# A change to a kernel

A Trainium2 kernel in raw Bass. Each change is traced through the code before it is run; then its result is given, and at the end why.

## The inputs

From the reference program:

~~~python
kernel_name = 'mk_decoder_postln_d1_seqx_r8_e5c724'
~~~

The reference program's inputs, by name, type and shape:

~~~text
x: float32 [32, 64, 128]
ctx_1024: float32 [32, 64, 128]
mask_BxS2_bf1: bool [32, 64]
L0_attn_Wq: float32 [128, 1024]
L0_attn_Wk: float32 [128, 1024]
L0_attn_Wv: float32 [128, 1024]
L0_attn_Wo: float32 [1024, 128]
L0_attn_rel_bias: float32 [32, 16]
L0_xattn_W_q: float32 [128, 128]
L0_xattn_b_q: float32 [128]
L0_xattn_W_k: float32 [128, 128]
L0_xattn_b_k: float32 [128]
L0_xattn_W_v: float32 [128, 128]
L0_xattn_b_v: float32 [128]
L0_xattn_W_o: float32 [128, 128]
L0_xattn_b_o: float32 [128]
L0_ffn_Wp1: float32 [128, 128]
L0_ffn_bp1: float32 [128]
L0_ffn_Wp2: float32 [128, 8]
L0_ffn_bp2: float32 [8]
L0_ffn_W1: float32 [8, 128, 256]
L0_ffn_b1: float32 [8, 256]
L0_ffn_W2: float32 [8, 256, 128]
L0_ffn_b2: float32 [8, 128]
L0_ffn_Wo: float32 [128, 128]
L0_ffn_bo: float32 [128]
~~~

## The kernel

This version passes the check below. Parts that the changes do not touch are left out, as marked.

~~~python
from contextlib import ExitStack
import numpy as np
import concourse.bass as bass
from concourse import mybir
F32 = mybir.dt.float32
F32R = mybir.dt.float32r
I32 = mybir.dt.int32
U32 = mybir.dt.uint32
U8 = mybir.dt.uint8
ALU = mybir.AluOpType
ACT = mybir.ActivationFunctionType
AX = mybir.AxisListType.X
B, S, D = 32, 64, 128
TOK = B * S
P = 128
NT = TOK // P
NP = NT // 2
PT = 2 * P
H, HD = 16, 64
J = H // 2
XD = D // H
BUCKETS, MAX_DIST = 32, 128
NREL = 2 * S - 1
E, F = 8, 256
FC = F // P
EPS = 1e-5
NEG = float(np.finfo(np.float32).max) / 2
VW = 2 * XD + 1
WSEL = 2 * F + FC + D
O_W2, O_B1, O_B2 = F, 2 * F, 2 * F + FC
WS = 4
NR = NT // WS
GROUPS = ((0, B - 2), (B - 2, 2))
def need(eng, sem, value):
    if isinstance(value, int) and value <= 0:
        return
    eng.wait_ge(sem, value)
def apart(eng, sem):
    eng.sem_inc(sem, 1)
def build(nc, din, out_dram):
    with ExitStack() as ctx:
        def sb(name, shape, dt=F32):
            return ctx.enter_context(nc.sbuf_tensor(name, shape, dt))
        def sem(name):
            return ctx.enter_context(nc.semaphore(name))
        SC = ctx.enter_context(nc.psum_tensor("SC", [P, 2, 512], F32))
        TR = ctx.enter_context(nc.psum_tensor("TR", [P, 2, 512], F32))
        AV = ctx.enter_context(nc.psum_tensor("AV", [P, 2, 512], F32))
        G = ctx.enter_context(nc.psum_tensor("G", [P, 2, 512], F32))
        def y_bank(u):
            return G[:, u, :] if u < 2 else AV[:, u % 2, :]
        def v_bank(u):
            return AV[:, u % 2, :]
        def w2_bank(n):
            return (TR[:, 0, :], TR[:, 1, :], AV[:, 1, :], SC[:, 0, :])[n]
        def b2_bank(n):
            return (SC[:, 1, :], AV[:, 1, :])[n]
        ident = sb("ident", [P, P])
        causal = sb("causal", [P, P])
        window = sb("window", [P, P])
# ... lines 61 to 66 left out
        bias = sb("bias", [P, J, S])
# ... lines 68 to 82 left out
        wp1 = sb("wp1", [D, P])
        bp1 = sb("bp1", [P, 1])
        wp2 = sb("wp2", [P, E])
        bp2 = sb("bp2", [B, E])
        w12 = sb("w12", [P, E * WSEL])
        w12v = w12[:, :].rearrange("p (e w) -> p e w", e=E)
        fwo = sb("fwo", [P, D])
        fbo = sb("fbo", [P, D])
        b2t = sb("b2t", [P, E])
# ... lines 92 to 97 left out
        Y = sb("Y", [P, 2, J, PT])
        V = sb("V", [P, 2, H * HD])
# ... lines 100 to 111 left out
        s2 = sb("s2", [P, J, 2, S])
# ... lines 113 to 116 left out
        z2, x2s = sb("z2", [P, D]), sb("x2s", [P, D])
# ... lines 118 to 123 left out
        x2t = sb("x2t", [P, TOK])
# ... lines 125 to 127 left out
        w2t = Y[:, :, :, :].rearrange("p a j t -> p (a j t)")[:, 0:E * F].rearrange("p (e f) -> p e f", e=E)
        wsel = sb("wsel", [P, WS, 2, WSEL])
        ht = sb("ht", [P, 2, 2, FC, S])
        gp = sb("gp", [P, B])
        lg, pe_, pr = (sb(n, [B, E]) for n in ("lg", "pexp", "prob"))
        lm, ls, lr = (sb(n, [B, 1]) for n in ("lm", "ls", "lr"))
        pm8 = sb("pm8", [B, 8])
        ix8 = sb("ix8", [B, 8], U32)
        ixf = sb("ixf", [B, 1])
        sel = sb("sel", [1, B], I32)
        scratch = nc.dram_tensor("rel_scratch", (H, S, NREL), F32).ap()
        names = """wait_apart c_ident c_table c_small c_m c_v c_wo c_x c_rel c_relst c_bias c_mask c_ffn c_w2t
# ... lines 140 to 142 left out
            z1_ok st1_ok mv1_ok ve1_ok rs1_ok x1_ok x1b_ok x1t_ps x1t_sb q_ps qpad_ok
            s2_ps s2_in s2_mx s2_sub s2_exp pt2_ps pt2_sb pv2_ps corr_ok den_ok rc2_ok on_ok ot_ps ot_sb wox_ps
            z2_ok st2_ok mv2_ok ve2_ok rs2_ok x2_ok x2_keep x2t_ps x2t_sb
            w2_ps w2_sb b2_ps b2_sb hid_ps hid_sb lg_ps lg_sb lm_ok pexp_ok ls_ok lr_ok prob_ok pm_ok ix_ok ixf_ok ixt_ps sel_ok
            wsel0_ok wsel1_ok h_ps h_sb f_ps y3_ok st3_ok mv3_ok ve3_ok rs3_ok out_ok out_st""".split()
        s = {n: sem(n) for n in names}
        block = ctx.enter_context(nc.Block())
# ... lines 150 to 197 left out
        def _(act):
            A = nc.scalar.activation
# ... lines 200 to 210 left out
            def y_out(q, u):
                act.wait_ge(s["y_ps"], 8 * q + u + 1)
                A(Y[:, :, u, :], y_bank(u).rearrange("p (a t) -> p a t", a=2), ACT.Copy).then_inc(s["y_sb"], 1)
            def v_out(q, u):
                act.wait_ge(s["v_ps"], 4 * q + u + 1)
                A(V[:, u // 2, (u % 2) * 512:(u % 2) * 512 + 512], v_bank(u), ACT.Copy).then_inc(s["v_sb"], 1)
# ... lines 217 to 220 left out
            def exp1(t, hh):
                act.wait_ge(s["s1_sub"], 2 * t + hh + 1)
                A(s1[:, 4 * hh:4 * hh + 4], s1[:, 4 * hh:4 * hh + 4], ACT.Exp).then_inc(s["s1_exp"], 1)
            def exp2(t, hh):
                act.wait_ge(s["s2_sub"], 2 * t + hh + 1)
                A(s2[:, 4 * hh:4 * hh + 4], s2[:, 4 * hh:4 * hh + 4], ACT.Exp).then_inc(s["s2_exp"], 1)
            def pt2_out(t):
                for hh in range(2):
                    act.wait_ge(s["pt2_ps"], 2 * t + hh + 1)
                    A(pt2[:, 4 * hh:4 * hh + 4, :], G[:, hh, :].rearrange("p (j n) -> p j n", j=4), ACT.Copy
                      ).then_inc(s["pt2_sb"], 1)
            def ot_out(t):
                act.wait_ge(s["ot_ps"], t + 1)
                A(ot[:, :], G[:, 1, 0:P], ACT.Copy).then_inc(s["ot_sb"], 1)
            def step(t, odd, prev=True, nxt=True, fill=True, q=None):
                if fill and not odd:
                    split_hi(q + 1)
                for hh in range(2):
# ... lines 239 to 251 left out
                      ).then_inc(s["at_sb"], 1)
                if prev:
                    pt2_out(t - 1)
                if nxt:
                    exp1(t + 1, 0)
                    exp1(t + 1, 1)
                act.wait_ge(s["x1t_ps"], t + 1)
                A(x1t[:, :], TR[:, 1, 0:P], ACT.Copy).then_inc(s["x1t_sb"], 1)
                if fill:
                    for f in range(2):
                        y_out(q + 1, 2 + f) if not odd else v_out(q + 1, f)
                if prev:
                    ot_out(t - 1)
                if fill:
                    for f in range(2, 4):
                        y_out(q + 1, 2 + f) if not odd else v_out(q + 1, f)
                    if not odd:
                        y_out(q + 1, 6)
                        y_out(q + 1, 7)
                if nxt:
                    kt_out(t + 1)
                if prev:
                    act.wait_ge(s["x2t_ps"], t)
                    A(x2t[:, bass.ds((t - 1) * P, P)], AV[:, 0, 0:P], ACT.Copy).then_inc(s["x2t_sb"], 1)
            act.wait_ge(s["rel_ps"], 1)
            A(rel[:, :], SC[0:H, 0, 0:NREL], ACT.Copy).then_inc(s["rel_sb"], 1)
            act.wait_ge(s["rel_sb"], 1)
            act.dma_start(scratch, rel[:, :].unsqueeze(1).broadcast_to([H, S, NREL])).then_inc(s["c_relst"], 16)
            split_hi(0)
            for n in range(4):
# ... lines 282 to 307 left out
                step(2 * q, False, q=q)
                step(2 * q + 1, True, q=q)
            step(NT - 2, False, fill=False)
            step(NT - 1, True, fill=False, nxt=False)
            def route_gelu(g):
                n = GROUPS[g][1]
                act.wait_ge(s["hid_ps"], g + 1)
                A(gp[:, 0:n], AV[:, 0, 0:n], ACT.Gelu, bias=bp1[:, 0:1]).then_inc(s["hid_sb"], 1)
                nc.scalar.preload_act_table(ACT.Exp)
            def route_exp(g):
                n = GROUPS[g][1]
                act.wait_ge(s["lm_ok"], g + 1)
                A(pe_[0:n, :], lg[0:n, :], ACT.Exp, bias=lm[0:n, 0:1]).then_inc(s["pexp_ok"], 1)
                nc.scalar.preload_act_table(ACT.Gelu)
            exp2(NT - 1, 0)
            exp2(NT - 1, 1)
            nc.scalar.preload_act_table(ACT.Gelu)
            pt2_out(NT - 1)
            route_gelu(0)
            ot_out(NT - 1)
            route_exp(0)
            def gelus(t, w):
                c = w % 2
                act.wait_ge(s["h_ps"], t + 1)
                need(act, s["f_ps"], t - 1)
                for b in range(2):
                    for f in range(FC):
                        A(ht[:, c, b, f, :], TR[:, c, (b * FC + f) * S:(b * FC + f + 1) * S], ACT.Gelu,
                          bias=wsel[:, w, b, O_B1 + f:O_B1 + f + 1]).then_inc(s["h_sb"], 1)
            def choose(t, w):
                need(act, s["f_ps"], t - WS + 1)
                e = act.value_load(sel[0:1, bass.ds(2 * t + 1, 1)], min_val=0, max_val=E - 1)
                A(wsel[:, w, 1, :], w12[:, bass.ds(e * WSEL, WSEL)], ACT.Copy).then_inc(s["wsel1_ok"], 1)
            def tile(t, w):
                if not isinstance(t, int) or t + 1 < NT:
                    gelus(t + 1, (w + 1) % WS)
                if not isinstance(t, int) or t + 3 < NT:
                    choose(t + 3, (w + 3) % WS)
            act.wait_ge(s["sel_ok"], 1)
            act.wait_ge(s["w2_sb"], 4)
            act.wait_ge(s["b2_sb"], 2)
            choose(0, 0)
            choose(1, 1)
            act.wait_ge(s["x2t_ps"], NT)
            A(x2t[:, TOK - P:TOK], G[:, 1, 0:P], ACT.Copy).then_inc(s["x2t_sb"], 1)
            gelus(0, 0)
            choose(2, 2)
            tile(0, 0)
            route_gelu(1)
            nc.scalar.preload_act_table(ACT.Gelu)
            tile(1, 1)
            nc.scalar.preload_act_table(ACT.Exp)
            route_exp(1)
            tile(2, 2)
            act.wait_ge(s["sel_ok"], 2)
            tile(3, 3)
            with act.Fori(1, NR - 1) as r:
                for w in range(WS):
                    tile(WS * r + w, w)
# ... lines 367 to 404 left out
                pl.tensor_tensor(x2[:, bass.ds(t * D, D)], x2s[:, :], x2s[:, :], ALU.add).then_inc(s["x2_keep"], 1)
# ... lines 406 to 437 left out
        def _(dve):
# ... lines 439 to 469 left out
            def mask2(t, hh):
                dve.wait_ge(s["s2_ps"], 2 * t + hh + 1)
                need(dve, s["pt2_ps"], 2 * t)
                js = slice(4 * hh, 4 * hh + 4)
                v.tensor_tensor(s2[:, js, :, :].rearrange("p j b k -> p j (b k)"),
                                SC[:, hh, :].rearrange("p (j n) -> p j n", j=4),
                                maskadd[:, bass.ds(t * P, P)].unsqueeze(1).broadcast_to([P, 4, P]), ALU.add
                                ).then_inc(s["s2_in"], 1)
            def max2(t, hh):
                dve.wait_ge(s["s2_in"], 2 * t + hh + 1)
                js = slice(4 * hh, 4 * hh + 4)
                v.tensor_reduce(mx2[:, js, :].rearrange("p j b -> p (j b)"), flat(s2[:, js, :, :]), axis=AX, op=ALU.max
                                ).then_inc(s["s2_mx"], 1)
            def sub2(t, hh):
                dve.wait_ge(s["s2_mx"], 2 * t + hh + 1)
                js = slice(4 * hh, 4 * hh + 4)
                v.tensor_tensor(flat(s2[:, js, :, :]), flat(s2[:, js, :, :]), wide(mx2, js), ALU.subtract
                                ).then_inc(s["s2_sub"], 1)
# ... lines 488 to 495 left out
            def split_lo(q):
                dve.wait_ge(s["xhi_ok"], q + 1)
                v.tensor_tensor(xlo[:, :], xt_in[:, :], xhi[:, :].bitcast(F32), ALU.subtract).then_inc(s["xlo_ok"], 1)
            def padding(t):
                dve.wait_ge(s["s2_mx"], 2 * t + 2)
                v.tensor_scalar(corr[:, :, :], mx2[:, :, :], -NEG, w0flag[:, 0:1], ALU.is_equal, ALU.mult
                                ).then_inc(s["corr_ok"], 1)
# ... lines 503 to 517 left out
            def variance2(t, c):
                dve.wait_ge(s["wox_ps"], t + 1)
                dve.wait_ge(s["x1b_ok"], t + 1)
                v.tensor_tensor(z2[:, :], G[:, 1, 0:D], x1b[:, c, :], ALU.add).then_inc(s["z2_ok"], 1)
                dve.wait_ge(s["z2_ok"], t + 1)
                v.bn_stats(st2[:, :], z2[:, :]).then_inc(s["st2_ok"], 1)
                dve.wait_ge(s["st2_ok"], t + 1)
                apart(dve, s["wait_apart"])
                v.bn_aggr(mv2[:, :], st2[:, :]).then_inc(s["mv2_ok"], 1)
                dve.wait_ge(s["mv2_ok"], t + 1)
                v.tensor_scalar(ve2[:, :], mv2[:, 1:2], EPS, None, ALU.add).then_inc(s["ve2_ok"], 1)
            def norm2(t):
                dve.wait_ge(s["rs2_ok"], t + 1)
                need(dve, s["x2_keep"], t)
                need(dve, s["x2t_ps"], t)
                v.tensor_scalar(x2s[:, :], z2[:, :], mv2[:, 0:1], rs2[:, 0:1], ALU.subtract, ALU.mult
                                ).then_inc(s["x2_ok"], 1)
            def step(t, odd, prev=True, nxt=True, fill=True, q=None):
                c = 1 if odd else 0
                if prev:
                    max2(t - 1, 0)
# ... lines 539 to 582 left out
                    v.tensor_scalar(qpad[rows, :, r, :], TR[rows, 0, 0:P].rearrange("p (b q) -> p b q", b=2),
                                    xbq[rows, 0:1], float(np.float32(XD ** -0.5)), ALU.add, ALU.mult
                                    ).then_inc(s["qpad_ok"], 1)
                if prev:
                    variance2(t - 1, 1 - c)
                mask2(t, 0)
                if prev:
                    norm2(t - 1)
                mask2(t, 1)
                if nxt:
                    value_block(t + 1, 1 - c)
            split_lo(0)
            for n in range(4):
                dve.wait_ge(s["m_hi"], n + 1)
                src = (TR, AV)[n // 2][:, n % 2, :].rearrange("p (j n) -> p j n", j=4)
# ... lines 598 to 626 left out
                step(2 * q, False, q=q)
                step(2 * q + 1, True, q=q)
            step(NT - 2, False, fill=False, q=NP - 1)
            step(NT - 1, True, fill=False, nxt=False, q=NP - 1)
            def route_logits(g):
                n = GROUPS[g][1]
                dve.wait_ge(s["lg_ps"], g + 1)
                v.tensor_tensor(lg[0:n, :], AV[0:n, 0, 0:E], bp2[0:n, :], ALU.add).then_inc(s["lg_sb"], 1)
                dve.wait_ge(s["lg_sb"], g + 1)
                v.tensor_reduce(lm[0:n, :], lg[0:n, :], axis=AX, op=ALU.max, negate=True).then_inc(s["lm_ok"], 1)
            def route_index(g):
                n = GROUPS[g][1]
                dve.wait_ge(s["pexp_ok"], g + 1)
                v.tensor_reduce(ls[0:n, :], pe_[0:n, :], axis=AX, op=ALU.add).then_inc(s["ls_ok"], 1)
                dve.wait_ge(s["ls_ok"], g + 1)
                v.reciprocal(lr[0:n, :], ls[0:n, :]).then_inc(s["lr_ok"], 1)
                dve.wait_ge(s["lr_ok"], g + 1)
                v.tensor_scalar(pr[0:n, :], pe_[0:n, :], lr[0:n, 0:1], None, ALU.mult).then_inc(s["prob_ok"], 1)
                dve.wait_ge(s["prob_ok"], g + 1)
                v.max(pm8[0:n, :], pr[0:n, :]).then_inc(s["pm_ok"], 1)
                dve.wait_ge(s["pm_ok"], g + 1)
                v.max_index(ix8[0:n, :], pm8[0:n, :], pr[0:n, :]).then_inc(s["ix_ok"], 1)
                dve.wait_ge(s["ix_ok"], g + 1)
                v.tensor_copy(ixf[0:n, :], ix8[0:n, 0:1]).then_inc(s["ixf_ok"], 1)
            def route_sel(g):
                first, n = GROUPS[g]
                dve.wait_ge(s["ixt_ps"], g + 1)
                v.tensor_copy(sel[:, first:first + n], AV[0:1, 0, 0:n]).then_inc(s["sel_ok"], 1)
            def w2_out(n):
                dve.wait_ge(s["w2_ps"], n + 1)
                v.tensor_copy(w12v[:, 2 * n:2 * n + 2, O_W2:O_B1], w2_bank(n).rearrange("p (e n) -> p e n", e=2)
                              ).then_inc(s["w2_sb"], 1)
            def b2_out(n):
                dve.wait_ge(s["b2_ps"], n + 1)
                v.tensor_tensor(w12v[:, 4 * n:4 * n + 4, O_B2:WSEL], b2_bank(n).rearrange("p (e n) -> p e n", e=4),
                                fbo[:, :].unsqueeze(1).broadcast_to([P, 4, D]), ALU.add).then_inc(s["b2_sb"], 1)
            for hh in range(2):
                max2(NT - 1, hh)
            for hh in range(2):
                sub2(NT - 1, hh)
            padding(NT - 1)
            dve.wait_ge(s["c_ffn"], 144)
            w2_out(0)
            w2_out(1)
            w2_out(2)
            out_norm(NT - 1)
            route_logits(0)
            w2_out(3)
            variance2(NT - 1, 1)
            b2_out(0)
            norm2(NT - 1)
            route_index(0)
            b2_out(1)
            route_sel(0)
            dve.wait_ge(s["sel_ok"], 1)
            dve.wait_ge(s["w2_sb"], 4)
            dve.wait_ge(s["b2_sb"], 2)
            dve.wait_ge(s["x2_keep"], NT)
            def choose(t, w):
                need(dve, s["f_ps"], t - WS + 1)
                e = dve.value_load(sel[0:1, bass.ds(2 * t, 1)], min_val=0, max_val=E - 1)
                v.tensor_copy(wsel[:, w, 0, :], w12[:, bass.ds(e * WSEL, WSEL)]).then_inc(s["wsel0_ok"], 1)
            def scale(t, c):
                dve.wait_ge(s["rs3_ok"], t + 1)
# ... lines 691 to 693 left out
            def tile(t, w, first=False):
# ... lines 695 to 708 left out
                v.bn_aggr(mv3[:, c, :], st3[:, :]).then_inc(s["mv3_ok"], 1)
                dve.wait_ge(s["mv3_ok"], t + 1)
                v.tensor_scalar(ve3[:, c:c + 1], mv3[:, c, 1:2], EPS, None, ALU.add).then_inc(s["ve3_ok"], 1)
            choose(0, 0)
            choose(1, 1)
            choose(2, 2)
            tile(0, 0, first=True)
            route_logits(1)
            tile(1, 1)
            route_index(1)
            tile(2, 2)
            tile(3, 3)
            route_sel(1)
            dve.wait_ge(s["sel_ok"], 2)
            with dve.Fori(1, NR - 1) as r:
                for w in range(WS):
                    tile(WS * r + w, w)
            for w in range(WS):
# ... lines 727 to 729 left out
        def _(pe):
# ... lines 731 to 735 left out
            def transposes(dst, src, free, done):
                for hh in range(2):
                    free(hh)
                    for j in range(4):
                        last = nc.tensor.transpose(dst[:, hh, j * P:(j + 1) * P],
                                                   src[:, 4 * hh + j, :, :].rearrange("p b k -> p (b k)"), ident[:, :])
                    last.then_inc(done, 1)
# ... lines 743 to 751 left out
            def unit(q, odd, f):
                if odd:
                    if f >= 2:
                        pe.wait_ge(s["v_sb"], 4 * q + f - 1)
                    v_unit(q, f)
                else:
                    if f >= 2:
                        pe.wait_ge(s["y_sb"], 8 * q + f + 1)
                    y_unit(q, f + 2)
# ... lines 761 to 776 left out
            def pv2(t, c):
                pe.wait_ge(s["pt2_sb"], 2 * t + 2)
                for j in range(J):
                    last = mm(G[:, 0, j * 2 * VW:(j + 1) * 2 * VW], pt2[:, j, :], vbd[:, c, j, :],
                              start=True, stop=True)
                last.then_inc(s["pv2_ps"], 1)
            def out_transpose(t):
                pe.wait_ge(s["on_ok"], 4 * t + 4)
                nc.tensor.transpose(G[:, 1, 0:P], on[:, :, :, :].rearrange("p r j d -> p (r j d)"), ident[:, :]
                                    ).then_inc(s["ot_ps"], 1)
            def out_product(t):
                pe.wait_ge(s["ot_sb"], t + 1)
                mm(G[:, 1, 0:D], ot[:, :], xwo[:, :], start=True, stop=True).then_inc(s["wox_ps"], 1)
            def step(t, odd, prev=True, nxt=True, fill=True, q=None):
                c = 1 if odd else 0
                transposes(TR, p1, lambda hh: pe.wait_ge(s["p1_ok"], 2 * t + hh + 1), s["pt1_ps"])
                if nxt:
                    if odd:
                        pe.wait_ge(s["xts_ok"], q + 2)
                        pe.wait_ge(s["y_sb"], 8 * (q + 2))
# ... lines 797 to 802 left out
                    y_unit(q + 1, 1)
                pe.wait_ge(s["v_sb"], 4 * (q + 1))
                need(pe, s["x2t_sb"], t - 1)
                for b in range(2):
                    rows = slice(b * S, (b + 1) * S)
                    for j in range(J):
                        if b == 0 and j % 4 == 0:
# ... lines 810 to 828 left out
                for j in range(J):
                    last = mm(TR[:, 0, 0:D], at[:, j, :, :].rearrange("p b q -> p (b q)"), wo[:, j, :],
                              start=(j == 0), stop=(j == J - 1))
                last.then_inc(s["wo_ps"], 1)
                if prev:
                    pv2(t - 1, 1 - c)
                if fill:
                    unit(q + 1, odd, 0)
                pe.wait_ge(s["x1_ok"], t + 1)
                nc.tensor.transpose(TR[:, 1, 0:P], x1[:, :], ident[:, :]).then_inc(s["x1t_ps"], 1)
                if fill:
                    unit(q + 1, odd, 1)
                pe.wait_ge(s["x1t_sb"], t + 1)
                mm(TR[:, 0, 0:P], xwq[:, :], x1t[:, :], start=True, stop=True).then_inc(s["q_ps"], 1)
                if prev:
                    out_transpose(t - 1)
                if fill:
                    unit(q + 1, odd, 2)
                if prev:
                    out_product(t - 1)
                if fill:
                    unit(q + 1, odd, 3)
                pe.wait_ge(s["qpad_ok"], 2 * (t + 1))
                pe.wait_ge(s["kbd_ok"], 2 * (t + 1))
                for hh in range(2):
                    if nxt:
                        pe.wait_ge(s["s1_in"], 2 * t + 3 + hh)
                    dst = SC[:, hh, :].rearrange("p (j b k) -> p j b k", j=4, b=2)
                    for b in range(2):
                        last = mm(dst[:, :, b, :], qpad[:, b, :, :].rearrange("p r q -> p (r q)"),
                                  kbd[:, b, 4 * hh:4 * hh + 4, :], start=True, stop=True)
                    last.then_inc(s["s2_ps"], 1)
                if fill and not odd:
                    for u in (6, 7):
# ... lines 863 to 868 left out
                if prev:
                    pe.wait_ge(s["x2_ok"], t)
                    if fill:
                        pe.wait_ge(*((s["v_sb"], 4 * (q + 1) + 3) if odd else (s["y_sb"], 8 * (q + 1) + 7)))
                    nc.tensor.transpose(AV[:, 0, 0:P], x2s[:, :], ident[:, :]).then_inc(s["x2t_ps"], 1)
            pe.wait_ge(s["c_table"], 32)
            mm(SC[0:H, 0, 0:NREL], table[:, :], onehot[:, :], start=True, stop=True).then_inc(s["rel_ps"], 1)
            pe.wait_ge(s["c_m"], 32)
            for n in range(4):
# ... lines 878 to 910 left out
            with pe.Fori(1, NP - 1) as q:
                step(2 * q, False, q=q)
                step(2 * q + 1, True, q=q)
            step(NT - 2, False, fill=False, q=NP - 1)
            step(NT - 1, True, fill=False, nxt=False, q=NP - 1)
            def route_hidden(g):
                first, n = GROUPS[g]
                mm(AV[:, 0, 0:n], wp1[:, :], x2t[:, first * S + S - 1:(first + n) * S:S], start=True, stop=True
                   ).then_inc(s["hid_ps"], 1)
            def route_logits(g):
                n = GROUPS[g][1]
                pe.wait_ge(s["hid_sb"], g + 1)
                mm(AV[0:n, 0, 0:E], gp[:, 0:n], wp2[:, :], start=True, stop=True).then_inc(s["lg_ps"], 1)
            def route_row(g):
                n = GROUPS[g][1]
                pe.wait_ge(s["ixf_ok"], g + 1)
                mm(AV[0:1, 0, 0:n], ixf[0:n, :], ident[0:n, 0:n], start=True, stop=True).then_inc(s["ixt_ps"], 1)
            def w2wo(n):
                for i in range(4):
                    e, f = 2 * n + i // 2, i % 2
                    last = mm(w2_bank(n)[:, i * D:(i + 1) * D], w2t[:, e, f * P:(f + 1) * P], fwo[:, :],
                              start=True, stop=True)
                last.then_inc(s["w2_ps"], 1)
            def b2wo(n):
                for i in range(4):
                    last = mm(b2_bank(n)[:, i * D:(i + 1) * D], b2t[:, 4 * n + i:4 * n + i + 1].broadcast_to([P, P]),
                              fwo[:, :], start=True, stop=True)
                last.then_inc(s["b2_ps"], 1)
            pe.wait_ge(s["c_ffn"], 144)
            pe.wait_ge(s["x2t_sb"], NT - 1)
            route_hidden(0)
            pe.wait_ge(s["c_w2t"], 16)
            w2wo(0)
            w2wo(1)
            def free2_last(hh):
                pe.wait_ge(s["s2_exp"], 2 * NT + hh - 1)
                if hh == 1:
                    pe.wait_ge(s["z2_ok"], NT - 1)
            transposes(G, s2, free2_last, s["pt2_ps"])
            w2wo(2)
            pv2(NT - 1, 1)
            route_logits(0)
            w2wo(3)
            out_transpose(NT - 1)
            b2wo(0)
            out_product(NT - 1)
            pe.wait_ge(s["w2_sb"], 3)
            b2wo(1)
            pe.wait_ge(s["x2_ok"], NT)
            nc.tensor.transpose(G[:, 1, 0:P], x2s[:, :], ident[:, :]).then_inc(s["x2t_ps"], 1)
            route_row(0)
            pe.wait_ge(s["w2_sb"], 4)
            pe.wait_ge(s["b2_sb"], 2)
            def up(t, w):
                c = w % 2
                need(pe, s["h_sb"], 4 * (t - 1))
                for b, chosen in ((0, "wsel0_ok"), (1, "wsel1_ok")):
                    pe.wait_ge(s[chosen], t + 1)
                    for f in range(FC):
                        last = mm(TR[:, c, (b * FC + f) * S:(b * FC + f + 1) * S], wsel[:, w, b, f * P:(f + 1) * P],
                                  x2t[:, bass.ds(t * P + b * S, S)], start=True, stop=True)
                last.then_inc(s["h_ps"], 1)
            def down(t, w):
                c = w % 2
                pe.wait_ge(s["h_sb"], 4 * (t + 1))
                need(pe, s["y3_ok"], t - 1)
                for b in range(2):
                    dst = SC[b * S:(b + 1) * S, c, 0:D]
                    for f in range(FC):
                        mm(dst, ht[:, c, b, f, :], wsel[:, w, b, O_W2 + f * D:O_W2 + (f + 1) * D],
                           start=(f == 0), stop=False)
                    last = mm(dst, ones[0:1, :], wsel[0:1, w, b, O_B2:WSEL], start=False, stop=True)
                last.then_inc(s["f_ps"], 1)
            up(0, 0)
            for w in range(WS):
                up(w + 1, (w + 1) % WS)
                down(w, w)
                if w == 0:
                    pe.wait_ge(s["sel_ok"], 1)
                    pe.wait_ge(s["x2t_sb"], NT)
                    route_hidden(1)
                elif w == 1:
                    route_logits(1)
                elif w == 3:
                    route_row(1)
            with pe.Fori(1, NR - 1) as r:
                for w in range(WS):
                    up(WS * r + w + 1, (w + 1) % WS)
# ... lines 999 to 1014 left out
def kernel(**inputs):
# ... lines 1016 to 1021 left out
    arrays = {
# ... lines 1023 to 1035 left out
        "causal": np.tile((pos[:, None] >= pos[None, :]).astype(np.float32), (2, 2)),
        "window": np.tile(np.where((pos[:, None] < S // 2) & (pos[None, :] >= S // 2), -2 * NEG, -NEG
# ... lines 1038 to 1043 left out
    din = {k: nc.dram_tensor(f"in_{k}", v.shape, mybir.dt.from_np(v.dtype), kind="ExternalInput").ap()
           for k, v in arrays.items()}
    out = nc.dram_tensor("out_x", (TOK, D), F32, kind="ExternalOutput").ap()
# ... lines 1047 to 1050 left out
~~~

## The check

Each version is built for the chip and then run in the instruction-level simulator with its race detector on. The run must end, and the outputs must be finite and agree with the reference within bounds. A version can fail by a data race, a semaphore race, a deadlock, NaN or inf, wrong values, a read of memory that it has not written, or a refusal by the build. The simulator fills memory that was never written with NaN and refuses most reads of bytes that still belong to an earlier tile. The race detector takes semaphore waits and drains, with what follows from them, as order. Queue order serves between TensorE's matmuls and transposes, except in the row-tile case below; on another engine it does not order a compute instruction's write after an earlier compute instruction's read, whatever the distance. It also counts as data races, when nothing orders them, two engines on one PSUM bank and 32-partition quadrant, reads included; two matmuls from different row tiles of one tiling mode into one bank and quadrant; and two Pool instructions in which different Q7 cores both read or both write the same 16 partitions, the cores being counted from each operand's start partition. A wait on an engine's compute instruction covers its earlier compute instructions. Most reads of SBUF or PSUM bytes last written under another tensor's name are refused, padding included.

## Change 1, to the kernel above

~~~diff
--- before.py
+++ after.py
@@ -30,7 +30,7 @@
 O_W2, O_B1, O_B2 = F, 2 * F, 2 * F + FC
 WS = 4
 NR = NT // WS
-GROUPS = ((0, B - 2), (B - 2, 2))
+GROUPS = ((0, B - 4), (B - 4, 4))
 def need(eng, sem, value):
     if isinstance(value, int) and value <= 0:
         return
@@ -51,10 +51,6 @@
             return G[:, u, :] if u < 2 else AV[:, u % 2, :]
         def v_bank(u):
             return AV[:, u % 2, :]
-        def w2_bank(n):
-            return (TR[:, 0, :], TR[:, 1, :], AV[:, 1, :], SC[:, 0, :])[n]
-        def b2_bank(n):
-            return (SC[:, 1, :], AV[:, 1, :])[n]
         ident = sb("ident", [P, P])
         causal = sb("causal", [P, P])
         window = sb("window", [P, P])
@@ -133,7 +129,7 @@
         lm, ls, lr = (sb(n, [B, 1]) for n in ("lm", "ls", "lr"))
         pm8 = sb("pm8", [B, 8])
         ix8 = sb("ix8", [B, 8], U32)
-        ixf = sb("ixf", [B, 1])
+        ixw, ixr = sb("ixw", [B, B]), sb("ixr", [B, B])
         sel = sb("sel", [1, B], I32)
         scratch = nc.dram_tensor("rel_scratch", (H, S, NREL), F32).ap()
         names = """wait_apart c_ident c_table c_small c_m c_v c_wo c_x c_rel c_relst c_bias c_mask c_ffn c_w2t
@@ -143,7 +139,7 @@
             z1_ok st1_ok mv1_ok ve1_ok rs1_ok x1_ok x1b_ok x1t_ps x1t_sb q_ps qpad_ok
             s2_ps s2_in s2_mx s2_sub s2_exp pt2_ps pt2_sb pv2_ps corr_ok den_ok rc2_ok on_ok ot_ps ot_sb wox_ps
             z2_ok st2_ok mv2_ok ve2_ok rs2_ok x2_ok x2_keep x2t_ps x2t_sb
-            w2_ps w2_sb b2_ps b2_sb hid_ps hid_sb lg_ps lg_sb lm_ok pexp_ok ls_ok lr_ok prob_ok pm_ok ix_ok ixf_ok ixt_ps sel_ok
+            w2_ps w2_sb b2_ps b2_sb hid_ps hid_sb lg_ps lg_sb lm_ok pexp_ok ls_ok lr_ok prob_ok pm_ok ix_ok ixw0_ok ixw_ok ixr_ok sel_ok
             wsel0_ok wsel1_ok h_ps h_sb f_ps y3_ok st3_ok mv3_ok ve3_ok rs3_ok out_ok out_st""".split()
         s = {n: sem(n) for n in names}
         block = ctx.enter_context(nc.Block())
@@ -232,7 +228,22 @@
             def ot_out(t):
                 act.wait_ge(s["ot_ps"], t + 1)
                 A(ot[:, :], G[:, 1, 0:P], ACT.Copy).then_inc(s["ot_sb"], 1)
-            def step(t, odd, prev=True, nxt=True, fill=True, q=None):
+            def x2t_out(t, bank):
+                act.wait_ge(s["x2t_ps"], t + 1)
+                A(x2t[:, bass.ds(t * P, P)], bank[:, 0:P], ACT.Copy).then_inc(s["x2t_sb"], 1)
+            def w2_out(n):
+                act.wait_ge(s["w2_ps"], n + 1)
+                A(w12v[:, 2 * n:2 * n + 2, O_W2:O_B1].rearrange("p e (c n) -> p e c n", c=FC),
+                  AV[:, n % 2, :].rearrange("p (e c n) -> p e c n", e=2, c=FC), ACT.Copy).then_inc(s["w2_sb"], 1)
+            def route_gelu(g, bank):
+                n = GROUPS[g][1]
+                act.wait_ge(s["hid_ps"], g + 1)
+                A(gp[:, 0:n], bank[:, 0:n], ACT.Gelu, bias=bp1[:, 0:1]).then_inc(s["hid_sb"], 1)
+            def route_exp(g):
+                n = GROUPS[g][1]
+                act.wait_ge(s["lm_ok"], g + 1)
+                A(pe_[0:n, :], lg[0:n, :], ACT.Exp, bias=lm[0:n, 0:1]).then_inc(s["pexp_ok"], 1)
+            def step(t, odd, prev=True, nxt=True, fill=True, q=None, final=False):
                 if fill and not odd:
                     split_hi(q + 1)
                 for hh in range(2):
@@ -252,6 +263,10 @@
                       ).then_inc(s["at_sb"], 1)
                 if prev:
                     pt2_out(t - 1)
+                if final:
+                    nc.scalar.preload_act_table(ACT.Gelu)
+                    route_gelu(0, SC[:, 1, :])
+                    nc.scalar.preload_act_table(ACT.Exp)
                 if nxt:
                     exp1(t + 1, 0)
                     exp1(t + 1, 1)
@@ -260,6 +275,9 @@
                 if fill:
                     for f in range(2):
                         y_out(q + 1, 2 + f) if not odd else v_out(q + 1, f)
+                elif final:
+                    w2_out(0)
+                    w2_out(1)
                 if prev:
                     ot_out(t - 1)
                 if fill:
@@ -268,11 +286,14 @@
                     if not odd:
                         y_out(q + 1, 6)
                         y_out(q + 1, 7)
+                elif final:
+                    w2_out(2)
+                    route_exp(0)
+                    w2_out(3)
                 if nxt:
                     kt_out(t + 1)
                 if prev:
-                    act.wait_ge(s["x2t_ps"], t)
-                    A(x2t[:, bass.ds((t - 1) * P, P)], AV[:, 0, 0:P], ACT.Copy).then_inc(s["x2t_sb"], 1)
+                    x2t_out(t - 1, AV[:, 0, :])
             act.wait_ge(s["rel_ps"], 1)
             A(rel[:, :], SC[0:H, 0, 0:NREL], ACT.Copy).then_inc(s["rel_sb"], 1)
             act.wait_ge(s["rel_sb"], 1)
@@ -308,24 +329,7 @@
                 step(2 * q, False, q=q)
                 step(2 * q + 1, True, q=q)
             step(NT - 2, False, fill=False)
-            step(NT - 1, True, fill=False, nxt=False)
-            def route_gelu(g):
-                n = GROUPS[g][1]
-                act.wait_ge(s["hid_ps"], g + 1)
-                A(gp[:, 0:n], AV[:, 0, 0:n], ACT.Gelu, bias=bp1[:, 0:1]).then_inc(s["hid_sb"], 1)
-                nc.scalar.preload_act_table(ACT.Exp)
-            def route_exp(g):
-                n = GROUPS[g][1]
-                act.wait_ge(s["lm_ok"], g + 1)
-                A(pe_[0:n, :], lg[0:n, :], ACT.Exp, bias=lm[0:n, 0:1]).then_inc(s["pexp_ok"], 1)
-                nc.scalar.preload_act_table(ACT.Gelu)
-            exp2(NT - 1, 0)
-            exp2(NT - 1, 1)
-            nc.scalar.preload_act_table(ACT.Gelu)
-            pt2_out(NT - 1)
-            route_gelu(0)
-            ot_out(NT - 1)
-            route_exp(0)
+            step(NT - 1, True, fill=False, nxt=False, final=True)
             def gelus(t, w):
                 c = w % 2
                 act.wait_ge(s["h_ps"], t + 1)
@@ -334,7 +338,8 @@
                     for f in range(FC):
                         A(ht[:, c, b, f, :], TR[:, c, (b * FC + f) * S:(b * FC + f + 1) * S], ACT.Gelu,
                           bias=wsel[:, w, b, O_B1 + f:O_B1 + f + 1]).then_inc(s["h_sb"], 1)
-            def choose(t, w):
+            def choose(t, w, group=0):
+                act.wait_ge(s["sel_ok"], group + 1)
                 need(act, s["f_ps"], t - WS + 1)
                 e = act.value_load(sel[0:1, bass.ds(2 * t + 1, 1)], min_val=0, max_val=E - 1)
                 A(wsel[:, w, 1, :], w12[:, bass.ds(e * WSEL, WSEL)], ACT.Copy).then_inc(s["wsel1_ok"], 1)
@@ -342,25 +347,32 @@
                 if not isinstance(t, int) or t + 1 < NT:
                     gelus(t + 1, (w + 1) % WS)
                 if not isinstance(t, int) or t + 3 < NT:
-                    choose(t + 3, (w + 3) % WS)
-            act.wait_ge(s["sel_ok"], 1)
+                    choose(t + 3, (w + 3) % WS, group=1)
+            act.wait_ge(s["c_ffn"], 144)
             act.wait_ge(s["w2_sb"], 4)
             act.wait_ge(s["b2_sb"], 2)
             choose(0, 0)
             choose(1, 1)
-            act.wait_ge(s["x2t_ps"], NT)
-            A(x2t[:, TOK - P:TOK], G[:, 1, 0:P], ACT.Copy).then_inc(s["x2t_sb"], 1)
+            exp2(NT - 1, 0)
+            exp2(NT - 1, 1)
+            nc.scalar.preload_act_table(ACT.Gelu)
             gelus(0, 0)
+            pt2_out(NT - 1)
+            gelus(1, 1)
             choose(2, 2)
-            tile(0, 0)
-            route_gelu(1)
-            nc.scalar.preload_act_table(ACT.Gelu)
-            tile(1, 1)
+            ot_out(NT - 1)
+            choose(3, 3)
+            gelus(2, 2)
+            choose(4, 0)
+            x2t_out(NT - 1, G[:, 1, :])
+            gelus(3, 3)
+            choose(5, 1)
+            route_gelu(1, AV[:, 0, :])
+            gelus(4, 0)
+            choose(6, 2)
             nc.scalar.preload_act_table(ACT.Exp)
             route_exp(1)
-            tile(2, 2)
-            act.wait_ge(s["sel_ok"], 2)
-            tile(3, 3)
+            nc.scalar.preload_act_table(ACT.Gelu)
             with act.Fori(1, NR - 1) as r:
                 for w in range(WS):
                     tile(WS * r + w, w)
@@ -532,7 +544,35 @@
                 need(dve, s["x2t_ps"], t)
                 v.tensor_scalar(x2s[:, :], z2[:, :], mv2[:, 0:1], rs2[:, 0:1], ALU.subtract, ALU.mult
                                 ).then_inc(s["x2_ok"], 1)
-            def step(t, odd, prev=True, nxt=True, fill=True, q=None):
+            def route_logits(g, bank):
+                n = GROUPS[g][1]
+                dve.wait_ge(s["lg_ps"], g + 1)
+                v.tensor_tensor(lg[0:n, :], bank[0:n, 0:E], bp2[0:n, :], ALU.add).then_inc(s["lg_sb"], 1)
+                dve.wait_ge(s["lg_sb"], g + 1)
+                v.tensor_reduce(lm[0:n, :], lg[0:n, :], axis=AX, op=ALU.max, negate=True).then_inc(s["lm_ok"], 1)
+            def route_index(g):
+                first, n = GROUPS[g]
+                dve.wait_ge(s["pexp_ok"], g + 1)
+                v.tensor_reduce(ls[0:n, :], pe_[0:n, :], axis=AX, op=ALU.add).then_inc(s["ls_ok"], 1)
+                dve.wait_ge(s["ls_ok"], g + 1)
+                v.reciprocal(lr[0:n, :], ls[0:n, :]).then_inc(s["lr_ok"], 1)
+                dve.wait_ge(s["lr_ok"], g + 1)
+                v.tensor_scalar(pr[0:n, :], pe_[0:n, :], lr[0:n, 0:1], None, ALU.mult).then_inc(s["prob_ok"], 1)
+                dve.wait_ge(s["prob_ok"], g + 1)
+                v.max(pm8[0:n, :], pr[0:n, :]).then_inc(s["pm_ok"], 1)
+                dve.wait_ge(s["pm_ok"], g + 1)
+                v.max_index(ix8[0:n, :], pm8[0:n, :], pr[0:n, :]).then_inc(s["ix_ok"], 1)
+                dve.wait_ge(s["ix_ok"], g + 1)
+                v.tensor_copy(ixw[0:n, 0:1], ix8[0:n, 0:1]).then_inc(s["ixw_ok"], 1)
+                dve.wait_ge(s["ixw_ok"], g + 1)
+                v.transpose(ixr[:, :], ixw[:, :]).then_inc(s["ixr_ok"], 1)
+                dve.wait_ge(s["ixr_ok"], g + 1)
+                v.tensor_copy(sel[:, first:first + n], ixr[0:1, 0:n]).then_inc(s["sel_ok"], 1)
+            def b2_out(n):
+                dve.wait_ge(s["b2_ps"], n + 1)
+                v.tensor_tensor(w12v[:, 4 * n:4 * n + 4, O_B2:WSEL], AV[:, n, :].rearrange("p (e n) -> p e n", e=4),
+                                fbo[:, :].unsqueeze(1).broadcast_to([P, 4, D]), ALU.add).then_inc(s["b2_sb"], 1)
+            def step(t, odd, prev=True, nxt=True, fill=True, q=None, final=False):
                 c = 1 if odd else 0
                 if prev:
                     max2(t - 1, 0)
@@ -583,6 +623,8 @@
                     v.tensor_scalar(qpad[rows, :, r, :], TR[rows, 0, 0:P].rearrange("p (b q) -> p b q", b=2),
                                     xbq[rows, 0:1], float(np.float32(XD ** -0.5)), ALU.add, ALU.mult
                                     ).then_inc(s["qpad_ok"], 1)
+                if final:
+                    route_logits(0, SC[:, 1, :])
                 if prev:
                     variance2(t - 1, 1 - c)
                 mask2(t, 0)
@@ -591,6 +633,11 @@
                 mask2(t, 1)
                 if nxt:
                     value_block(t + 1, 1 - c)
+                if nxt and not fill:
+                    dve.wait_ge(s["c_ffn"], 144)
+                    b2_out(0)
+                    b2_out(1)
+            v.memset(ixw[:, :], 0.0).then_inc(s["ixw0_ok"], 1)
             split_lo(0)
             for n in range(4):
                 dve.wait_ge(s["m_hi"], n + 1)
@@ -627,61 +674,7 @@
                 step(2 * q, False, q=q)
                 step(2 * q + 1, True, q=q)
             step(NT - 2, False, fill=False, q=NP - 1)
-            step(NT - 1, True, fill=False, nxt=False, q=NP - 1)
-            def route_logits(g):
-                n = GROUPS[g][1]
-                dve.wait_ge(s["lg_ps"], g + 1)
-                v.tensor_tensor(lg[0:n, :], AV[0:n, 0, 0:E], bp2[0:n, :], ALU.add).then_inc(s["lg_sb"], 1)
-                dve.wait_ge(s["lg_sb"], g + 1)
-                v.tensor_reduce(lm[0:n, :], lg[0:n, :], axis=AX, op=ALU.max, negate=True).then_inc(s["lm_ok"], 1)
-            def route_index(g):
-                n = GROUPS[g][1]
-                dve.wait_ge(s["pexp_ok"], g + 1)
-                v.tensor_reduce(ls[0:n, :], pe_[0:n, :], axis=AX, op=ALU.add).then_inc(s["ls_ok"], 1)
-                dve.wait_ge(s["ls_ok"], g + 1)
-                v.reciprocal(lr[0:n, :], ls[0:n, :]).then_inc(s["lr_ok"], 1)
-                dve.wait_ge(s["lr_ok"], g + 1)
-                v.tensor_scalar(pr[0:n, :], pe_[0:n, :], lr[0:n, 0:1], None, ALU.mult).then_inc(s["prob_ok"], 1)
-                dve.wait_ge(s["prob_ok"], g + 1)
-                v.max(pm8[0:n, :], pr[0:n, :]).then_inc(s["pm_ok"], 1)
-                dve.wait_ge(s["pm_ok"], g + 1)
-                v.max_index(ix8[0:n, :], pm8[0:n, :], pr[0:n, :]).then_inc(s["ix_ok"], 1)
-                dve.wait_ge(s["ix_ok"], g + 1)
-                v.tensor_copy(ixf[0:n, :], ix8[0:n, 0:1]).then_inc(s["ixf_ok"], 1)
-            def route_sel(g):
-                first, n = GROUPS[g]
-                dve.wait_ge(s["ixt_ps"], g + 1)
-                v.tensor_copy(sel[:, first:first + n], AV[0:1, 0, 0:n]).then_inc(s["sel_ok"], 1)
-            def w2_out(n):
-                dve.wait_ge(s["w2_ps"], n + 1)
-                v.tensor_copy(w12v[:, 2 * n:2 * n + 2, O_W2:O_B1], w2_bank(n).rearrange("p (e n) -> p e n", e=2)
-                              ).then_inc(s["w2_sb"], 1)
-            def b2_out(n):
-                dve.wait_ge(s["b2_ps"], n + 1)
-                v.tensor_tensor(w12v[:, 4 * n:4 * n + 4, O_B2:WSEL], b2_bank(n).rearrange("p (e n) -> p e n", e=4),
-                                fbo[:, :].unsqueeze(1).broadcast_to([P, 4, D]), ALU.add).then_inc(s["b2_sb"], 1)
-            for hh in range(2):
-                max2(NT - 1, hh)
-            for hh in range(2):
-                sub2(NT - 1, hh)
-            padding(NT - 1)
-            dve.wait_ge(s["c_ffn"], 144)
-            w2_out(0)
-            w2_out(1)
-            w2_out(2)
-            out_norm(NT - 1)
-            route_logits(0)
-            w2_out(3)
-            variance2(NT - 1, 1)
-            b2_out(0)
-            norm2(NT - 1)
-            route_index(0)
-            b2_out(1)
-            route_sel(0)
-            dve.wait_ge(s["sel_ok"], 1)
-            dve.wait_ge(s["w2_sb"], 4)
-            dve.wait_ge(s["b2_sb"], 2)
-            dve.wait_ge(s["x2_keep"], NT)
+            step(NT - 1, True, fill=False, nxt=False, q=NP - 1, final=True)
             def choose(t, w):
                 need(dve, s["f_ps"], t - WS + 1)
                 e = dve.value_load(sel[0:1, bass.ds(2 * t, 1)], min_val=0, max_val=E - 1)
@@ -709,17 +702,31 @@
                 v.bn_aggr(mv3[:, c, :], st3[:, :]).then_inc(s["mv3_ok"], 1)
                 dve.wait_ge(s["mv3_ok"], t + 1)
                 v.tensor_scalar(ve3[:, c:c + 1], mv3[:, c, 1:2], EPS, None, ALU.add).then_inc(s["ve3_ok"], 1)
+            dve.wait_ge(s["ixw0_ok"], 1)
+            route_index(0)
+            dve.wait_ge(s["sel_ok"], 1)
+            dve.wait_ge(s["w2_sb"], 4)
+            dve.wait_ge(s["b2_sb"], 2)
             choose(0, 0)
+            for hh in range(2):
+                max2(NT - 1, hh)
+            for hh in range(2):
+                sub2(NT - 1, hh)
             choose(1, 1)
+            padding(NT - 1)
             choose(2, 2)
+            out_norm(NT - 1)
+            dve.wait_ge(s["x2_keep"], NT - 1)
             tile(0, 0, first=True)
-            route_logits(1)
+            variance2(NT - 1, 1)
+            norm2(NT - 1)
             tile(1, 1)
+            tile(2, 2)
+            route_logits(1, AV[:, 0, :])
+            tile(3, 3)
             route_index(1)
-            tile(2, 2)
-            tile(3, 3)
-            route_sel(1)
             dve.wait_ge(s["sel_ok"], 2)
+            dve.wait_ge(s["x2_keep"], NT)
             with dve.Fori(1, NR - 1) as r:
                 for w in range(WS):
                     tile(WS * r + w, w)
@@ -787,9 +794,41 @@
             def out_product(t):
                 pe.wait_ge(s["ot_sb"], t + 1)
                 mm(G[:, 1, 0:D], ot[:, :], xwo[:, :], start=True, stop=True).then_inc(s["wox_ps"], 1)
-            def step(t, odd, prev=True, nxt=True, fill=True, q=None):
+            def route_hidden(g, bank):
+                first, n = GROUPS[g]
+                mm(bank[:, 0:n], wp1[:, :], x2t[:, first * S + S - 1:(first + n) * S:S], start=True, stop=True
+                   ).then_inc(s["hid_ps"], 1)
+            def route_logits(g, bank):
+                n = GROUPS[g][1]
+                pe.wait_ge(s["hid_sb"], g + 1)
+                mm(bank[0:n, 0:E], gp[:, 0:n], wp2[:, :], start=True, stop=True).then_inc(s["lg_ps"], 1)
+            def w2wo(n):
+                if n >= 2:
+                    pe.wait_ge(s["w2_sb"], n - 1)
+                for i in range(4):
+                    e, f = 2 * n + i // 2, i % 2
+                    last = mm(AV[:, n % 2, i * D:(i + 1) * D], w2t[:, e, f * P:(f + 1) * P], fwo[:, :],
+                              start=True, stop=True)
+                last.then_inc(s["w2_ps"], 1)
+            def b2wo(n):
+                for i in range(4):
+                    last = mm(AV[:, n, i * D:(i + 1) * D], b2t[:, 4 * n + i:4 * n + i + 1].broadcast_to([P, P]),
+                              fwo[:, :], start=True, stop=True)
+                last.then_inc(s["b2_ps"], 1)
+            def step(t, odd, prev=True, nxt=True, fill=True, q=None, final=False):
                 c = 1 if odd else 0
+                def between(f):
+                    if fill:
+                        unit(q + 1, odd, f)
+                    elif final:
+                        w2wo(f)
+                    elif f < 2:
+                        b2wo(f)
                 transposes(TR, p1, lambda hh: pe.wait_ge(s["p1_ok"], 2 * t + hh + 1), s["pt1_ps"])
+                if final:
+                    pe.wait_ge(s["s2_in"], 2 * t)
+                    pe.wait_ge(s["x2t_sb"], NT - 2)
+                    route_hidden(0, SC[:, 1, :])
                 if nxt:
                     if odd:
                         pe.wait_ge(s["xts_ok"], q + 2)
@@ -803,6 +842,8 @@
                     y_unit(q + 1, 1)
                 pe.wait_ge(s["v_sb"], 4 * (q + 1))
                 need(pe, s["x2t_sb"], t - 1)
+                if final:
+                    pe.wait_ge(s["b2_sb"], 2)
                 for b in range(2):
                     rows = slice(b * S, (b + 1) * S)
                     for j in range(J):
@@ -832,27 +873,27 @@
                 last.then_inc(s["wo_ps"], 1)
                 if prev:
                     pv2(t - 1, 1 - c)
-                if fill:
-                    unit(q + 1, odd, 0)
+                between(0)
                 pe.wait_ge(s["x1_ok"], t + 1)
                 nc.tensor.transpose(TR[:, 1, 0:P], x1[:, :], ident[:, :]).then_inc(s["x1t_ps"], 1)
-                if fill:
-                    unit(q + 1, odd, 1)
+                between(1)
                 pe.wait_ge(s["x1t_sb"], t + 1)
                 mm(TR[:, 0, 0:P], xwq[:, :], x1t[:, :], start=True, stop=True).then_inc(s["q_ps"], 1)
+                if final:
+                    route_logits(0, SC[:, 1, :])
                 if prev:
                     out_transpose(t - 1)
-                if fill:
-                    unit(q + 1, odd, 2)
+                between(2)
                 if prev:
                     out_product(t - 1)
-                if fill:
-                    unit(q + 1, odd, 3)
+                between(3)
                 pe.wait_ge(s["qpad_ok"], 2 * (t + 1))
                 pe.wait_ge(s["kbd_ok"], 2 * (t + 1))
                 for hh in range(2):
                     if nxt:
                         pe.wait_ge(s["s1_in"], 2 * t + 3 + hh)
+                    elif hh == 1:
+                        pe.wait_ge(s["lg_sb"], 1)
                     dst = SC[:, hh, :].rearrange("p (j b k) -> p j b k", j=4, b=2)
                     for b in range(2):
                         last = mm(dst[:, :, b, :], qpad[:, b, :, :].rearrange("p r q -> p (r q)"),
@@ -870,6 +911,8 @@
                     pe.wait_ge(s["x2_ok"], t)
                     if fill:
                         pe.wait_ge(*((s["v_sb"], 4 * (q + 1) + 3) if odd else (s["y_sb"], 8 * (q + 1) + 7)))
+                    else:
+                        pe.wait_ge(*((s["w2_sb"], 3) if final else (s["b2_sb"], 1)))
                     nc.tensor.transpose(AV[:, 0, 0:P], x2s[:, :], ident[:, :]).then_inc(s["x2t_ps"], 1)
             pe.wait_ge(s["c_table"], 32)
             mm(SC[0:H, 0, 0:NREL], table[:, :], onehot[:, :], start=True, stop=True).then_inc(s["rel_ps"], 1)
@@ -911,56 +954,10 @@
             with pe.Fori(1, NP - 1) as q:
                 step(2 * q, False, q=q)
                 step(2 * q + 1, True, q=q)
+            pe.wait_ge(s["c_ffn"], 144)
             step(NT - 2, False, fill=False, q=NP - 1)
-            step(NT - 1, True, fill=False, nxt=False, q=NP - 1)
-            def route_hidden(g):
-                first, n = GROUPS[g]
-                mm(AV[:, 0, 0:n], wp1[:, :], x2t[:, first * S + S - 1:(first + n) * S:S], start=True, stop=True
-                   ).then_inc(s["hid_ps"], 1)
-            def route_logits(g):
-                n = GROUPS[g][1]
-                pe.wait_ge(s["hid_sb"], g + 1)
-                mm(AV[0:n, 0, 0:E], gp[:, 0:n], wp2[:, :], start=True, stop=True).then_inc(s["lg_ps"], 1)
-            def route_row(g):
-                n = GROUPS[g][1]
-                pe.wait_ge(s["ixf_ok"], g + 1)
-                mm(AV[0:1, 0, 0:n], ixf[0:n, :], ident[0:n, 0:n], start=True, stop=True).then_inc(s["ixt_ps"], 1)
-            def w2wo(n):
-                for i in range(4):
-                    e, f = 2 * n + i // 2, i % 2
-                    last = mm(w2_bank(n)[:, i * D:(i + 1) * D], w2t[:, e, f * P:(f + 1) * P], fwo[:, :],
-                              start=True, stop=True)
-                last.then_inc(s["w2_ps"], 1)
-            def b2wo(n):
-                for i in range(4):
-                    last = mm(b2_bank(n)[:, i * D:(i + 1) * D], b2t[:, 4 * n + i:4 * n + i + 1].broadcast_to([P, P]),
-                              fwo[:, :], start=True, stop=True)
-                last.then_inc(s["b2_ps"], 1)
-            pe.wait_ge(s["c_ffn"], 144)
-            pe.wait_ge(s["x2t_sb"], NT - 1)
-            route_hidden(0)
             pe.wait_ge(s["c_w2t"], 16)
-            w2wo(0)
-            w2wo(1)
-            def free2_last(hh):
-                pe.wait_ge(s["s2_exp"], 2 * NT + hh - 1)
-                if hh == 1:
-                    pe.wait_ge(s["z2_ok"], NT - 1)
-            transposes(G, s2, free2_last, s["pt2_ps"])
-            w2wo(2)
-            pv2(NT - 1, 1)
-            route_logits(0)
-            w2wo(3)
-            out_transpose(NT - 1)
-            b2wo(0)
-            out_product(NT - 1)
-            pe.wait_ge(s["w2_sb"], 3)
-            b2wo(1)
-            pe.wait_ge(s["x2_ok"], NT)
-            nc.tensor.transpose(G[:, 1, 0:P], x2s[:, :], ident[:, :]).then_inc(s["x2t_ps"], 1)
-            route_row(0)
-            pe.wait_ge(s["w2_sb"], 4)
-            pe.wait_ge(s["b2_sb"], 2)
+            step(NT - 1, True, fill=False, nxt=False, q=NP - 1, final=True)
             def up(t, w):
                 c = w % 2
                 need(pe, s["h_sb"], 4 * (t - 1))
@@ -981,18 +978,28 @@
                            start=(f == 0), stop=False)
                     last = mm(dst, ones[0:1, :], wsel[0:1, w, b, O_B2:WSEL], start=False, stop=True)
                 last.then_inc(s["f_ps"], 1)
+            def free2_last(hh):
+                pe.wait_ge(s["s2_exp"], 2 * NT + hh - 1)
+                if hh == 1:
+                    pe.wait_ge(s["z2_ok"], NT - 1)
             up(0, 0)
-            for w in range(WS):
-                up(w + 1, (w + 1) % WS)
-                down(w, w)
-                if w == 0:
-                    pe.wait_ge(s["sel_ok"], 1)
-                    pe.wait_ge(s["x2t_sb"], NT)
-                    route_hidden(1)
-                elif w == 1:
-                    route_logits(1)
-                elif w == 3:
-                    route_row(1)
+            transposes(G, s2, free2_last, s["pt2_ps"])
+            up(1, 1)
+            pv2(NT - 1, 1)
+            down(0, 0)
+            out_transpose(NT - 1)
+            up(2, 2)
+            out_product(NT - 1)
+            down(1, 1)
+            pe.wait_ge(s["x2_ok"], NT)
+            nc.tensor.transpose(G[:, 1, 0:P], x2s[:, :], ident[:, :]).then_inc(s["x2t_ps"], 1)
+            up(3, 3)
+            pe.wait_ge(s["x2t_sb"], NT)
+            route_hidden(1, AV[:, 0, :])
+            down(2, 2)
+            route_logits(1, AV[:, 0, :])
+            up(4, 0)
+            down(3, 3)
             with pe.Fori(1, NR - 1) as r:
                 for w in range(WS):
                     up(WS * r + w + 1, (w + 1) % WS)
~~~

### Trace

1. The hunks, in order.
- `GROUPS`: 28 and 4 batches. `w2_bank`/`b2_bank` removed. `ixf` becomes `ixw, ixr` [32,32]. Semaphores `ixf_ok ixt_ps` become `ixw0_ok ixw_ok ixr_ok`.
- ACT: `x2t_out` and `w2_out` are added (`w2_out` was on DVE), and the route helpers are moved up. `final` hooks use SC bank 1 and AV. The tail order is new, and `choose` waits on `sel_ok`.
- DVE: `route_logits(g, bank)`, `route_index` with `v.transpose`, and `b2_out` from AV in step 14. An early memset and a new tail.
- PE: `between(f)` puts `b2wo` in step 14 and `w2wo` in step 15. `route_hidden(0)` and `route_logits(0)` go in SC bank 1. There are new waits and a new tail.

2. Group bounds. NT = 16. Group 0 needs batches 0..27, which are tiles 0..13. PE waits `s["x2t_sb"], NT - 2` = 14, and ACT's count 14 is tile 13. The slice 63:1792:64 has 28 columns; group 1's 1855:2048:64 has 4. `choose(t)` reads sel 2t and 2t+1. Prologue t ≤ 6 reads at most index 13, inside group 0. ACT waits `sel_ok` 2 for t ≥ 7, and DVE waits 2 before its loop, whose first `choose` is taken to be 7. Bounds agree.

3. Is SC bank 1 free for `route_hidden(0)` in step 15? `pe.wait_ge(s["s2_in"], 2 * t)` = 30 covers `mask2(14)`, both halves. Step 14's score products had already waited on `s1_in` 31 and 32. ACT reads the bank in `route_gelu(0)`. PE overwrites it after `hid_sb` 1, DVE reads it, and `elif hh == 1: pe.wait_ge(s["lg_sb"], 1)` precedes the last scores. Each change of engine on that bank has a semaphore, as the Trainium skill's PSUM page asks for bank and quadrant.

4. Can step 15 lock? ACT order: at copies, `pt2_out(14)`, gelu 0, x1t, w2_out 0 and 1, ot(14), w2_out 2, route_exp 0, w2_out 3, x2t(14). PE order: hidden, at, pt2, wo, pv2(14), w2wo 0, x1t, w2wo 1, q, logits, ot, w2wo 2 (w2_sb 1), product, w2wo 3 (w2_sb 2), then the qpad wait. DVE gives qpad, then logits. `route_exp(0)` needs `lm_ok`, which follows PE logits and DVE qpad; neither waits for w2_out 3. No cycle among these.

5. AV in step 14. `b2wo(0)` and `b2wo(1)` write banks 0 and 1 where units 0 and 1 sat in earlier steps. x2t(12) has left, by `need(pe, s["x2t_sb"], t - 1)` = 13, and the wo product needs the at copies first. The x2t(13) transpose waits `b2_sb` 1. Step 15's at products wait `b2_sb` 2 and `x2t_sb` 14. DVE reaches `b2_out` after `value_block(15)`. Which bank the key transposes use for kt is left out, so an AV bank 1 overlap there cannot be checked.

6. AV in step 15. w2wo 0 to 3 alternate banks 0, 1, 0, 1. Reuse waits for w2_sb 1 and 2. The x2t(14) transpose into bank 0 waits `w2_sb` 3, so w2_out 2 has read it. `route_hidden(1)` in bank 0 waits `x2t_sb` 16, past the copy of tile 14. Bank 1 gets no printed writer afterwards. Four `start=True` matmuls per bank do not damage one another: the Trainium skill's PSUM page says such a start clears bits, not data, and these columns do not accumulate across the four.

7. Sources of the moved products. b2t and fwo: PE waits `c_ffn` 144 before step 14. bp1 on ACT follows through `hid_ps`; bp2 and fbo on DVE follow its own `c_ffn` wait. w2t aliases Y; PE waits `c_w2t` 16 before step 15. Could that DMA itself await something in step 15? Its issue lines are left out. The last use of Y, scores for tile 15, falls in step 14 (`nxt`), so the new place is feasible; the exact condition stays unseen.

8. The index path. `ixw` is memset whole and `ixw0_ok` is awaited, so the transpose reads no unwritten bytes. The Trainium skill allows the VectorE transpose on 32x32 blocks, and [32,32] is exactly one. Column 0 becomes row 0, and `ixr[0:1, 0:n]` goes to sel from partition 0. Group 1 rewrites `ixw[0:4, 0]` only; its stale rows land beyond column 4, outside the copy. Rewriting ixw is ordered by `ixr_ok` 1, ixr by `sel_ok` 1, and pr, pm8 and ix8 by their chain waits. lg and lm are ordered by `pexp_ok`, and gp by `lm_ok` 1 on ACT.

9. The new tail. DVE: index 0, choose 0, max/sub 15, choose 1, padding, choose 2, out_norm 15, tile 0. PE: up 0, s2 transposes, up 1, pv2 15, down 0, ot 15. `up(0)` writes TR bank 0, whose last reader is counted in `qpad_ok` 32; bank 1 is cleared by `x1t_sb` 16. The s2 transposes wait for s2_exp 31 and 32 and `z2_ok` 15. ACT does exp2 after choose 1, and DVE's sub2 follows choose 0. `gelus(0)` needs up 0 only, pt2_out the transposes, `gelus(1)` up 1. down 0 writes SC bank 0; `s2_exp` 32 implies `mask2(15)` has read both banks.

10. Later in the tail. up 2 needs h_sb 4 and both choose 2, which precede out_norm on DVE and ot_out on ACT. down 1 needs h_sb 8. The x2s transpose waits x2_ok 16, so DVE must pass tile 0 and `variance2(15)`. tile 0 needs f_ps 1, already issued; `wox_ps` 16 comes before down 1. Pool is unchanged: it appears to serve ve2(15) before ve3(0), its lines being left out. If tile 0 needed rs3(0) this would lock, but `first=True` marks the tile with no earlier one to scale, and `scale` waits rs3 t+1. The tile body is partly unseen.

11. On to the loop. up 3 needs choose 3 (DVE in tile 0, ACT after ot_out). ACT's x2t(15) waits 16, then PE's hidden 1. down 2 needs h_sb 12 and y3 1; logits 1 needs ACT past gelus 3 and choose 5 (f_ps 2). up 4 needs h_sb 12 and choose 4; down 3 needs y3 2. `gelus(4)` and `choose(6)` need f_ps 3. `route_exp(1)` needs DVE logits after tile 2. ACT's first loop trip is gelus 5, choose 7; PE's is up 5, down 4. These match at r = 1, and the steady counts of r = 2 are unaltered.

12. Slot reuse. `choose(4, 0)` overwrites wsel slot 0 after f_ps 1; down 0 awaited h_sb 4, so gelus 0's bias reads are done. DVE's tiles 0 to 3 read x2 tiles kept by `x2_keep` 15; tile 15 runs after the wait for 16. `norm2(15)` has x2_keep 15 and x2t_ps 15 before rewriting x2s.

13. Shapes. ACT `w2_out` writes [P,2,2,128] from 512 columns, matching O_W2:O_B1 = 256 wide. PSUM reads on ACT and DVE are legal.

14. Weighing. No printed line fails. The riskiest new access is the SC bank 1 reuse amid the attention scores, closed by `s2_in` 30 before and `lg_sb` 1 after. Residual risk sits in the unseen kt bank, Pool tail and w2t issue condition. The forecast is a pass.

Verdict before the run: it passes the check (chance of passing: 77 in 100).

### Result

The version passed the check.

## Why change 1 passed

A near version deadlocked:

~~~text
DeadlockException: Deadlock detected!
simulate(): machine quiescent with 44 timeline(s) still parked — deadlock:
  core 0 I-1129: parked on SemWait { wait: SyncWait { sync_type: semaphore, id: 163, ant_name: Some("s2_ps"), wait_mode: sem_ge_imm, wait_value: Some(1), wait_reg: None }, receive_overhead_ns: 7 }
  core 0 I-214: parked on SemWait { wait: SyncWait { sync_type: semaphore, id: 130, ant_name: Some("y_ps"), wait_mode: sem_ge_imm, wait_value: Some(13), wait_reg: None }, receive_overhead_ns: 8 }
[cut]
~~~

From that version to this one (the hunks that bear on the fault; 10 others are left out):

~~~diff
--- before.py
+++ after.py
@@ -816,15 +816,15 @@
                               fwo[:, :], start=True, stop=True)
                 last.then_inc(s["b2_ps"], 1)
-            def step(t, odd, prev=True, nxt=True, fill=True, q=None, last=False):
+            def step(t, odd, prev=True, nxt=True, fill=True, q=None, final=False):
                 c = 1 if odd else 0
                 def between(f):
                     if fill:
                         unit(q + 1, odd, f)
-                    elif last:
+                    elif final:
                         w2wo(f)
                     elif f < 2:
                         b2wo(f)
                 transposes(TR, p1, lambda hh: pe.wait_ge(s["p1_ok"], 2 * t + hh + 1), s["pt1_ps"])
-                if last:
+                if final:
                     pe.wait_ge(s["s2_in"], 2 * t)
                     pe.wait_ge(s["x2t_sb"], NT - 2)
@@ -880,5 +880,5 @@
                 pe.wait_ge(s["x1t_sb"], t + 1)
                 mm(TR[:, 0, 0:P], xwq[:, :], x1t[:, :], start=True, stop=True).then_inc(s["q_ps"], 1)
-                if last:
+                if final:
                     route_logits(0, SC[:, 1, :])
                 if prev:
@@ -913,5 +913,5 @@
                         pe.wait_ge(*((s["v_sb"], 4 * (q + 1) + 3) if odd else (s["y_sb"], 8 * (q + 1) + 7)))
                     else:
-                        pe.wait_ge(*((s["w2_sb"], 3) if last else (s["b2_sb"], 1)))
+                        pe.wait_ge(*((s["w2_sb"], 3) if final else (s["b2_sb"], 1)))
                     nc.tensor.transpose(AV[:, 0, 0:P], x2s[:, :], ident[:, :]).then_inc(s["x2t_ps"], 1)
             pe.wait_ge(s["c_table"], 32)
~~~

The easiest place to break was the flag itself. PE's `step` assigns `last` in its own body: `last = mm(TR[:, 0, 0:D], at[:, j, :, :]...`. The near version also used `last` as the parameter, so a False argument became an instruction object, taken as true. The passing version reads `final`, which no printed line rebinds.

The message fits step 0. After the q product, `if last:` called `route_logits(0, SC[:, 1, :])`, whose `pe.wait_ge(s["hid_sb"], g + 1)` needs 1. ACT first raises `hid_sb` in its step 15. So PE likely parked there; its own park is not in the printed part.

Both printed parks follow. `y_ps` at 13 is `8 * q + u + 1` with q = 1, u = 4, the product of `unit(q + 1, odd, 2)`; units 0 and 1 precede the stop and unit 2 follows it. `s2_ps` at 1 is `mask2(0, 0)`, whose scores come later still.

Had step 14 been reached, `between` would also have chosen `w2wo`, and its last transpose `w2_sb` 3 (not run). The rule is Python's scoping, read from the code; the message places the stop.

On a chip. No chip run of this version is shown, and a pass in the simulator leaves that open.

The trace in hindsight. The forecast was right. Steps 3 and 4 carry most of it: `s2_in` 30, `hid_sb` 1 and `lg_sb` 1 order SC bank 1, and the waits of step 15 form no cycle. Both take `final` as False before step 15; no step asked whether the body rebinds the flag, which is the near version's fault.

Steps 5 (kt bank), 7 (w2t issue), 10 ("it appears to serve ve2(15) before ve3(0)") and 11 (DVE's choose 3 inside tile 0) rested on left-out lines or a guess. The pass settles these for the simulator only.

To carry over. When a change adds a flag parameter to a long builder function, check that the body does not assign that name before a later test of it, tests inside closures included: here `last = mm(...)` would have switched final-step waits on in step 0.
